# A change to a kernel

A Trainium2 kernel in raw Bass. Each change is traced through the code before it is run; then its result is given, and at the end why.

## The inputs

From the reference program:

~~~python
kernel_name = 'mk_gnn_resnorm_d1_gnn_r8_7d9113'
_drawn_inputs = setup_inputs
def setup_inputs(seed: int=0):
    np.random.seed(seed)
    _w = jnp.asarray
    def _rec_inputs():
        import jax
        import jax.numpy as jnp
        _gk = jax.random.key(seed)
        x = -0.000202 + 1 * jax.random.normal(jax.random.fold_in(_gk, 1), (6250, 128), jnp.float32)
        src = jax.random.randint(jax.random.fold_in(_gk, 2), (100000,), 0, 6250, jnp.int32)
        dst = jax.random.randint(jax.random.fold_in(_gk, 3), (100000,), 0, 6250, jnp.int32)
        _o = jnp.argsort(dst, stable=True)
        src = src[_o]
        dst = dst[_o]
        edge_attr_10 = 0.000254407 + 0.99978 * jax.random.normal(jax.random.fold_in(_gk, 11), (100000, 10), jnp.float32)
        return (x, src, dst, edge_attr_10)
    x, src, dst, edge_attr_10 = _rec_inputs()
    def _L0_gnn_setup():
        import jax, jax.numpy as jnp
        import numpy as np
        N_NODES = 6250
        N_EDGES = 100000
        NODE_DIM = 128
        EDGE_DIM = 10
        IN_DIM = 2 * NODE_DIM + EDGE_DIM
        BN_EPS = 1e-05
        key = jax.random.key(seed)
        ks = jax.random.split(key, 8)
        h = jax.random.normal(ks[0], (N_NODES, NODE_DIM), dtype=jnp.float32)
        edge_index = jax.random.randint(ks[1], (2, N_EDGES), 0, N_NODES, dtype=jnp.int64)
        edge_feat = jax.random.normal(ks[2], (N_EDGES, EDGE_DIM), dtype=jnp.float32)
        scale = 1.0 / np.sqrt(IN_DIM)
        gate_w = jax.random.normal(ks[3], (IN_DIM, NODE_DIM), dtype=jnp.float32) * scale
        gate_b = jax.random.normal(ks[4], (NODE_DIM,), dtype=jnp.float32) * scale
        cand_w = jax.random.normal(ks[5], (IN_DIM, NODE_DIM), dtype=jnp.float32) * scale
        cand_b = jax.random.normal(ks[6], (NODE_DIM,), dtype=jnp.float32) * scale
        bn_gamma = jnp.ones((NODE_DIM,), dtype=jnp.float32)
        bn_beta = jnp.zeros((NODE_DIM,), dtype=jnp.float32)
        return {'h': h, 'edge_index': edge_index, 'edge_feat': edge_feat, 'gate_w': gate_w, 'gate_b': gate_b, 'cand_w': cand_w, 'cand_b': cand_b, 'bn_gamma': bn_gamma, 'bn_beta': bn_beta}
    _L0_gnn_all = _L0_gnn_setup()
    _L0_gnn_in = {k: v for k, v in _L0_gnn_all.items() if k in ('gate_w', 'gate_b', 'cand_w', 'cand_b', 'bn_gamma', 'bn_beta')}
    del _L0_gnn_all
    return {'x': x, 'src': src, 'dst': dst, 'edge_attr_10': edge_attr_10, 'L0_gnn_gate_w': _L0_gnn_in['gate_w'], 'L0_gnn_gate_b': _L0_gnn_in['gate_b'], 'L0_gnn_cand_w': _L0_gnn_in['cand_w'], 'L0_gnn_cand_b': _L0_gnn_in['cand_b'], 'L0_gnn_bn_gamma': _L0_gnn_in['bn_gamma'], 'L0_gnn_bn_beta': _L0_gnn_in['bn_beta']}
def setup_inputs(seed=0):
    import zlib
    import numpy as np
    out = dict(_drawn_inputs(seed))
    spreads = {'L0_gnn_bn_gamma': (1.0, 0.2), 'L0_gnn_bn_beta': (0.0, 0.1)}
    factors = {'L0_gnn_gate_b': 8.0, 'L0_gnn_cand_b': 8.0}
    for name, (base, spread) in spreads.items():
        noise = np.random.default_rng([zlib.crc32(name.encode()), seed]).standard_normal(out[name].shape)
        drawn = base * np.exp(spread * noise) if base else spread * noise
        out[name] = jnp.asarray(drawn.astype(out[name].dtype))
    for name, factor in factors.items():
        out[name] = (out[name] * factor).astype(out[name].dtype)
    return out
~~~

## The kernel

This version passes the check below. Parts that the changes do not touch are left out, as marked.

~~~python
from contextlib import ExitStack
import concourse.bass as bass
from concourse import mybir
P = 128
ALU = mybir.AluOpType
ACT = mybir.ActivationFunctionType
F32 = mybir.dt.float32
BF16 = mybir.dt.bfloat16
I32 = mybir.dt.int32
U32 = mybir.dt.uint32
AX_X = mybir.AxisListType.X
BN_EPS = 1e-5
LN_EPS = 1e-5
def gnn_kernel(nc, x, src, dst, edge_attr, gate_w, gate_b, cand_w, cand_b, gamma, beta, out):
    N, D = x.shape
    E, A = edge_attr.shape
    D2 = 2 * D
    NB = -(-N // P)
    LAST = N - (NB - 1) * P
    assert D == P and NB % 2 == 1 and NB % 7 == 0
    CH = 17
    EP = -(-E // (P * 2 * CH)) * 2 * CH
    TAIL = E - (P - 1) * EP
# ... lines 24 to 31 stand in the diff
    tiles = (E + NB * (P - 1)) // P
    GROUPS = -(-tiles // (G * OHR)) * OHR
    T = GROUPS * G
    ITERS = GROUPS // OHR
    GROWS = G * P
# ... lines 37 to 39 left out
    FILL = 8
    FROWS = T // FILL
    NCH = 7
    CB = NB // NCH
    CW = CB * D
    with ExitStack() as ctx:
        def sb(name, shape, dt=F32):
            return ctx.enter_context(nc.sbuf_tensor(name, shape, dt))
        def psum(name, shape, dt=F32):
            return ctx.enter_context(nc.psum_tensor(name, shape, dt))
        def sem(name):
            return ctx.enter_context(nc.semaphore(name))
        records = nc.dram_tensor("records", [SPARE + GROWS * P // G, REC], F32, kind="Internal").ap()
        dst_table = nc.dram_tensor("dst_table", [NB * P, D2], F32, kind="Internal").ap()
        ident = sb("ident", [P, P])
        below = sb("below", [P, P])
        upto = sb("upto", [P, P])
        ones = sb("ones", [P, P])
        node_iota = sb("node_iota", [P, P])
        tile_iota = sb("tile_iota", [NB, T])
# ... lines 60 to 77 stand in the diff
        total_i = sb("total_i", [NB, 1], I32)
        block_tiles = sb("block_tiles", [NB, 1])
        block_end = sb("block_end", [NB, 1])
        tiles_below = sb("tiles_below", [NB, NB])
        begun = sb("begun", [NB, T])
# ... lines 83 to 100 stand in the diff
        parts = shared[:, 4 * GW:6 * GW].rearrange("p (s w) -> p s w", s=2)
# ... lines 102 to 109 stand in the diff
        node_rstd = sb("node_rstd", [P, NB])
        z_ps = psum("z_ps", [P, 2, GW])
# ... lines 112 to 117 stand in the diff
                S[n] = sem(n)
# ... lines 119 to 132 stand in the diff
         message_ready, summed, agg_added) = mk(
            "hot_ready", "turned", "hot_t_ready", "z_done", "z_added", "logs_ready", "parts_ready",
            "gate_ready", "message_ready", "summed", "agg_added")
        (xs_loaded, col_sum, mean_ready, centered, squared, sq_sum, var_ready, std_ready, f_neg, f_log, f_y,
         f_sq, f_rstd, f_out, out_stored, nstep) = mk(
            "xs_loaded", "col_sum", "mean_ready", "centered", "squared", "sq_sum", "var_ready", "std_ready", "f_neg",
            "f_log", "f_y", "f_sq", "f_rstd", "f_out", "out_stored", "nstep")
# ... lines 140 to 155 stand in the diff
        @block.sync
        def _(sp):
# ... lines 158 to 185 stand in the diff
            def load_records(base, u):
                g, r = base + u, u % RING
                after(sp, z_added, g - RING + 1)
                sp.dma_start(rec[:, r, :, :].rearrange("p j c -> p (j c)"),
                             rec_in[bass.ds(g, 1)].rearrange("g p w -> (g p) w")).then_inc(rec_loaded[r], 16)
            steps(sp, 0, load_records)
            sp.wait_ge(z_done, GROUPS)
            sp.dma_start(xs[:, 0:(NB - 1) * D].rearrange("p (b d) -> p b d", d=D),
                         x[0:(NB - 1) * P, :].rearrange("(b p) d -> p b d", p=P)).then_inc(xs_loaded, 16)
            sp.dma_start(xs[0:LAST, (NB - 1) * D:NB * D], x[(NB - 1) * P:N, :]).then_inc(xs_loaded, 16)
            for c in range(NCH):
                sp.wait_ge(f_out, c + 1)
                b0, b1 = c * CB, min((c + 1) * CB, NB - 1)
                sp.dma_start(out[b0 * P:b1 * P, :].rearrange("(b p) d -> p b d", p=P),
# ... lines 200 to 207 stand in the diff
                      allow_small_or_imprecise_dtypes=True).then_inc(consts_ready, 1)
            pool.iota(tile_iota[:, :], pattern=[[1, T]], base=0, channel_multiplier=0,
                      allow_small_or_imprecise_dtypes=True).then_inc(consts_ready, 1)
            pool.iota(pos[:, :], pattern=[[1, EP]], base=SPARE - TAIL, channel_multiplier=0,
                      allow_small_or_imprecise_dtypes=True).then_inc(consts_ready, 1)
            pool.memset(ones[:, :], 1.0).then_inc(consts_ready, 1)
            pool.memset(attr_t[:, :, :], 1.0).then_inc(consts_ready, 1)
            pool.wait_ge(consts_ready, 5)
            pool.affine_select(out=ident[:, :], in_=ones[:, :], compare_op=ALU.is_equal, fill=0.0, base=0,
                               pattern=[[-1, P]], channel_multiplier=1).then_inc(consts_ready, 1)
            pool.affine_select(out=below[:, :], in_=ones[:, :], compare_op=ALU.is_gt, fill=0.0, base=0,
# ... lines 219 to 228 stand in the diff
                            out=records, out_offset=bass.IndirectOffsetOnAxis(ap=stage_row[:, h, c:c + 1], axis=0),
                            in_=stage[:, h, c, :], in_offset=None).then_inc(scattered[h], 16)
            def gather(g, r, it):
                pool.wait_ge(rec_loaded[r], it)
                pool.sem_inc(taken_up, 1)
                for j in range(G):
                    pool.indirect_dma_start(
# ... lines 236 to 243 stand in the diff
        @block.scalar
        def _(act):
            for k, (w, b) in enumerate(((gate_w, gate_b), (cand_w, cand_b))):
                cols = slice(k * D, (k + 1) * D)
                act.dma_start(w_src[:, cols], w[0:D, :]).then_inc(weights_loaded, 16)
                act.dma_start(w_dst[:, cols], w[D:2 * D, :]).then_inc(weights_loaded, 16)
                act.dma_start(w_edge[0:A, cols], w[2 * D:2 * D + A, :]).then_inc(weights_loaded, 16)
                act.dma_start(w_edge[A:A + 1, cols], b.rearrange("(a d) -> a d", a=1)).then_inc(weights_loaded, 16)
            act.dma_start(gamma_row[:, 0:D], gamma.rearrange("(a d) -> a d", a=1)).then_inc(weights_loaded, 16)
            act.dma_start(gamma_row[:, D:D2], beta.rearrange("(a d) -> a d", a=1)).then_inc(weights_loaded, 16)
            act.wait_ge(cleared, 2)
# ... lines 255 to 283 stand in the diff
                stage_columns(k * CH, k % 2, k // 2)
            act.wait_ge(rows_ready, 2)
            with act.Fori(first_stages // 2, STAGES // 2) as i:
                for h in range(2):
                    stage_columns(i * (2 * CH) + h * CH, h, i)
            nc.scalar.preload_act_table_set("natural_log_exp_and_others")
            def step(base, u):
                s = base + u
                if live(base, u, 1):
                    act.wait_ge(turned, s)
# ... lines 294 to 300 stand in the diff
                    after(act, parts_ready, s - 4)
                    nc.scalar.activation(neg[:, b, :], z[:, b, :], ACT.Abs).then_inc(logs_ready, 1)
                    act.wait_ge(logs_ready, s * 3 - 8)
                    nc.scalar.activation(neg[:, b, :], neg[:, b, :], ACT.Exp, scale=-1.0).then_inc(logs_ready, 1)
                    act.wait_ge(logs_ready, s * 3 - 7)
                    nc.scalar.activation(neg[:, b, :], neg[:, b, :], ACT.Ln, bias=1.0).then_inc(logs_ready, 1)
                if live(base, u, 4):
                    b = (u - 4) % 2
                    act.wait_ge(parts_ready, s - 3)
                    gate = parts[:, b, :].rearrange("p (j d) -> p j d", d=D2)[:, :, 0:D]
                    nc.scalar.activation(gate, gate, ACT.Exp).then_inc(gate_ready, 1)
# ... lines 312 to 320 left out
            for c in range(NCH):
                part = sq[:, c * CW:(c + 1) * CW]
# ... lines 323 to 326 left out
            for c in range(NCH):
                part = sq[:, c * CW:(c + 1) * CW]
# ... lines 329 to 333 left out
        def _(dve):
            v = nc.vector
            v.memset(src_i[:, :], NB * P).then_inc(cleared, 1)
            v.memset(fill[:, :, :], 0.0).then_inc(nstep, 1)
            dve.wait_ge(nstep, 1)
            v.memset(fill[:, :, LO:LO + 1], -1.0).then_inc(cleared, 1)
            v.memset(dst_i[96:P, TAIL:EP], 0).then_inc(cleared, 1)
            v.memset(shared[96:P, TAIL * A:EP * A], 0.0).then_inc(cleared, 1)
            dve.wait_ge(src_loaded, 32)
            v.tensor_scalar(lo_i[:, :], src_i[:, :], P - 1, None, ALU.bitwise_and).then_inc(src_split, 1)
            v.tensor_scalar(row_i[:, :], src_i[:, :], 7, None, ALU.logical_shift_right).then_inc(src_split, 1)
            dve.wait_ge(src_split, 2)
            v.tensor_copy(lo_f[:, :], lo_i[:, :]).then_inc(src_split, 1)
# ... lines 347 to 357 stand in the diff
            v.tensor_copy(total_i[:, :], total_f[:, :]).then_inc(base_step, 1)
            dve.wait_ge(base_step, 2)
            v.tensor_scalar(total_i[:, :], total_i[:, :], 7, None, ALU.logical_shift_right).then_inc(base_step, 1)
            dve.wait_ge(base_step, 3)
            v.tensor_copy(block_tiles[:, :], total_i[:, :]).then_inc(base_step, 1)
            dve.wait_ge(base_step, 4)
            v.tensor_scalar(tiles_below[:, :], below[0:NB, 0:NB], block_tiles[:, 0:1], None, ALU.mult).then_inc(base_step, 1)
            dve.wait_ge(base_ps, 2)
            v.tensor_scalar(first[:, :], attr_ps[:, 256:256 + NB], float(P), -1.0, ALU.mult, ALU.add).then_inc(base_step, 1)
            v.tensor_copy(block_end[:, :], attr_ps[0:NB, 256 + NB:257 + NB]).then_inc(base_step, 1)
            dve.wait_ge(base_step, 7)
            v.tensor_tensor(first[:, :], first[:, :], attr_ps[:, 0:NB], ALU.add).then_inc(base_step, 1)
            v.tensor_scalar(begun[:, :], tile_iota[:, :], block_end[:, 0:1], None, ALU.is_ge).then_inc(base_step, 1)
# ... lines 371 to 387 stand in the diff
                v.tensor_scalar(lo_i[:, t0:t1], row_i[:, t0:t1], 7, G - 1, ALU.logical_shift_right, ALU.bitwise_and).then_inc(nstep, 1)
                v.tensor_scalar(row_i[:, t0:t1], row_i[:, t0:t1], 7 + GH, 7 + GH, ALU.logical_shift_right, ALU.logical_shift_left).then_inc(nstep, 1)
                dve.wait_ge(nstep, done + 6)
                v.tensor_tensor(row_i[:, t0:t1], row_i[:, t0:t1], src_i[:, t0:t1], ALU.bitwise_or).then_inc(nstep, 1)
                dve.wait_ge(nstep, done + 7)
# ... lines 393 to 399 stand in the diff
                    v.tensor_copy(gb[:, :], sum_ps[:, 0, 0:D2]).then_inc(gb_ready, 1)
            def step(base, u):
                s = base + u
                if live(base, u, 3):
                    r, b = (u - 3) % RING, (u - 3) % 2
                    dve.wait_ge(gathered[r], fills(base, u, 3, 16 * G))
                    dve.wait_ge(z_done, s - 2)
                    after(dve, parts_ready, s - 4)
                    v.tensor_tensor(z[:, b, :], z_ps[:, b, :], dst_rows[:, r, :, :].rearrange("p j d -> p (j d)"),
                                    ALU.add).then_inc(z_added, 1)
                if live(base, u, 0):
# ... lines 411 to 419 stand in the diff
                    after(dve, message_ready, s - 5)
                    for k, op in enumerate((ALU.min, ALU.max)):
                        def half(a):
                            return a[:, b, :].rearrange("p (j d) -> p j d", d=D2)[:, :, k * D:(k + 1) * D]
                        last = v.scalar_tensor_tensor(out=half(parts), in0=half(z), scalar=0.0, in1=half(neg), op0=op,
                                                      op1=ALU.add if k else ALU.subtract)
                    last.then_inc(parts_ready, 1)
                if live(base, u, 5):
                    b = (u - 5) % 2
                    dve.wait_ge(gate_ready, s - 4)
                    after(dve, summed, s - 6)
                    halves = parts[:, b, :].rearrange("p (j d) -> p j d", d=D2)
                    v.tensor_tensor(message[:, b, :].rearrange("p (j d) -> p j d", d=D), halves[:, :, 0:D],
                                    halves[:, :, D:D2], ALU.mult).then_inc(message_ready, 1)
                if live(base, u, 7):
                    dve.wait_ge(summed, s - 6)
                    for j in range(G):
                        at = nc.vector.value_load(tile_block[0:1, bass.ds((s - 7) * G + j, 1)], min_val=0, max_val=NB - 1)
                        after(dve, agg_added, (s - 7) * G + j)
                        part = agg[:, bass.ds(at * D, D)]
                        v.tensor_tensor(part, part, sum_ps[:, (u - 7) % 2, j * D:(j + 1) * D], ALU.add).then_inc(agg_added, 1)
            steps(dve, 7, step)
            dve.wait_ge(agg_added, T)
            base = 14
# ... lines 444 to 503 left out
            v.tensor_scalar(node_rstd[:, :], node_rstd[:, :], 1.0 / D, LN_EPS, ALU.mult, ALU.add).then_inc(f_rstd, 1)
# ... lines 505 to 508 left out
            for c in range(NCH):
                rb = node_rstd[:, c * CB:(c + 1) * CB]
                v.tensor_tensor(blocks(agg, c), blocks(agg, c), rb.unsqueeze(2).to_broadcast([P, CB, D]),
# ... lines 512 to 551 stand in the diff
                    pe.wait_ge(hot_ready, s)
# ... lines 553 to 559 stand in the diff
                    pe.wait_ge(hot_t_ready, s - 1)
                    after(pe, z_added, s - 3)
# ... lines 562 to 570 stand in the diff
                    after(pe, agg_added, (s - 7) * G)
                    o, b = (u - 6) % OHR, (u - 6) % 2
                    for j in range(G):
                        mm = pe.matmul(sum_ps[:, b, j * D:(j + 1) * D], hot[:, o, j * P:(j + 1) * P],
                                       message[:, b, j * D:(j + 1) * D], start=True, stop=True)
                    mm.then_inc(summed, 1)
# ... lines 577 to 605 left out
~~~

## The check

Each version is built for the chip and then run in the instruction-level simulator with its race detector on. The run must end, and the outputs must be finite and agree with the reference within bounds. A version can fail by a data race, a semaphore race, a deadlock, NaN or inf, wrong values, a read of memory that it has not written, or a refusal by the build. The simulator fills memory that was never written with NaN and refuses most reads of bytes that still belong to an earlier tile.

## Change 1, to the kernel above

~~~diff
--- before.py
+++ after.py
@@ -24,8 +24,11 @@
     assert 0 < TAIL <= EP
     STAGES = EP // CH
     COLS = [(0, 6 * CH), (6 * CH, EP)]
-    REC = A + 2
-    LO, DST = A, A + 1
+    K = 6 * A
+    LO = K // 2
+    DST = LO + 1
+    REC = DST + 1
+    KB = K + 3
     G = 4
     RING = 4
     OHR = 8
@@ -60,18 +63,18 @@
         w_src = sb("w_src", [P, D2])
         w_dst = sb("w_dst", [P, D2])
         w_edge = sb("w_edge", [A + 1, D2])
+        w_parts = sb("w_parts", [A + 1, 3, D2], BF16)
+        w_stack = sb("w_stack", [KB, D2], BF16)
+        ident_bf = sb("ident_bf", [P, P], BF16)
+        minus_ident = sb("minus_ident", [P, P], BF16)
         gamma_row = sb("gamma_row", [1, D2])
         gb = sb("gb", [P, D2])
-        src_i = sb("src_i", [P, EP], I32)
-        dst_i = sb("dst_i", [P, EP], I32)
-        lo_i = sb("lo_i", [P, EP], I32)
-        lo_f = sb("lo_f", [P, EP])
+        ranking = sb("ranking", [P, 7 * EP])
+        def rank_buf(k, dt=F32):
+            return ranking[:, k * EP:(k + 1) * EP] if dt is F32 else ranking[:, k * EP:(k + 1) * EP].bitcast(dt)
+        src_i, dst_i, lo_i, row_i = (rank_buf(k, I32) for k in range(4))
+        lo_f, pos, spare = (rank_buf(k) for k in (4, 5, 6))
         hi_f = sb("hi_f", [P, EP], BF16)
-        eq = sb("eq", [P, EP], mybir.dt.int16)
-        eqb = sb("eqb", [P, EP], BF16)
-        cum = sb("cum", [P, EP])
-        pos = sb("pos", [P, EP])
-        row_i = sb("row_i", [P, EP], I32)
         count = sb("count", [P, NB])
         first = sb("first", [P, NB])
         total_f = sb("total_f", [NB, 1])
@@ -83,18 +86,21 @@
         tile_block = sb("tile_block", [1, T], I32)
         stage = sb("stage", [P, 2, CH, REC])
         stage_row = sb("stage_row", [P, 2, CH], I32)
-        fill = sb("fill", [P, FROWS, REC])
-        x_in = sb("x_in", [P, 2, D])
+        x_in = sb("x_in", [P, RING, D])
         x_t = sb("x_t", [P, 2, D])
-        src_table = sb("src_table", [P, NB * D2])
-        dst_out = sb("dst_out", [P, 2, D2])
+        src_parts = sb("src_parts", [P, NB * 3 * D2], BF16)
+        dst_out = sb("dst_out", [P, RING, D2])
         shared = sb("shared", [P, EP * A])
         attr = shared[:, :].rearrange("p (t a) -> p t a", a=A)
         rec = sb("rec", [P, RING, G, REC])
-        dst_rows = sb("dst_rows", [P, RING, G, D2])
+        assert RING * G * D2 <= 7 * EP
+        dst_rows = ranking[:, 0:RING * G * D2].rearrange("p (r j d) -> p r j d", r=RING, j=G)
         hot = sb("hot", [P, OHR, G * P])
-        hot_t = sb("hot_t", [P, 2, G * P])
-        attr_t = sb("attr_t", [A + 1, 2, G * P])
+        assert FROWS * REC + 2 * D2 <= OHR * G * P
+        fill = hot[:, :, :].rearrange("p u n -> p (u n)")[:, 0:FROWS * REC].rearrange("p (r c) -> p r c", c=REC)
+        src_rest = hot[:, :, :].rearrange("p u n -> p (u n)")[:, OHR * G * P - 2 * D2:].rearrange("p (b d) -> p b d", b=2)
+        hot_t = sb("hot_t", [P, 2, G * P], BF16)
+        attr_t = sb("attr_t", [KB, 2, G * P], BF16)
         GW = G * D2
         z = shared[:, 0:2 * GW].rearrange("p (s w) -> p s w", s=2)
         neg = shared[:, 2 * GW:4 * GW].rearrange("p (s w) -> p s w", s=2)
@@ -102,8 +108,13 @@
         message = shared[:, 6 * GW:7 * GW].rearrange("p (s w) -> p s w", s=2)
         assert 7 * GW <= EP * A
         agg = sb("agg", [P, NB * D])
-        xs = src_table[:, 0:NB * D]
-        sq = src_table[:, NB * D:2 * NB * D]
+        assert 6 * EP <= NB * D
+        eq = agg[:, 0:3 * EP // 2].bitcast(mybir.dt.int16).rearrange("p (k t) -> p k t", k=3)
+        eqb = agg[:, 3 * EP // 2:3 * EP].bitcast(BF16).rearrange("p (k t) -> p k t", k=3)
+        cum = agg[:, 3 * EP:6 * EP].rearrange("p (k t) -> p k t", k=3)
+        BUF = (0, 1, 0, 1, 0, 1, 2)
+        xs = src_parts[:, 0:2 * NB * D].bitcast(F32)
+        sq = src_parts[:, 2 * NB * D:4 * NB * D].bitcast(F32)
         mean = sb("mean", [P, D])
         rstd = sb("rstd", [P, D])
         node_mean = sb("node_mean", [P, NB])
@@ -112,6 +123,12 @@
         hot_ps = psum("hot_ps", [P, G * P])
         attr_ps = psum("attr_ps", [P, G * P])
         sum_ps = psum("sum_ps", [P, 2, G * D])
+        def src_ps(b):
+            return z_ps[:, b, 0:D2]
+        def dst_ps(b):
+            return z_ps[:, b, 512:512 + D2]
+        def src_part(nb, k):
+            return src_parts[:, bass.ds(nb * (3 * D2) + k * D2, D2)]
         S = {}
         def mk(*names):
             for n in names:
@@ -119,14 +136,17 @@
             return [S[n] for n in names]
         (src_loaded, dst_loaded, attr_loaded, weights_loaded, consts_ready, seq_done) = mk(
             "src_loaded", "dst_loaded", "attr_loaded", "weights_loaded", "consts_ready", "seq_done")
-        (cleared, src_split, counted, ranked, rows_ready, base_ps, base_step) = mk(
-            "cleared", "src_split", "counted", "ranked", "rows_ready", "base_ps", "base_step")
-        (filled, staged, taken_up, tile_blocks_ready, gb_ps, gb_ready) = mk(
-            "filled", "staged", "taken_up", "tile_blocks_ready", "gb_ps", "gb_ready")
+        (cleared, src_split, counted, rows_ready, base_ps, base_step) = mk(
+            "cleared", "src_split", "counted", "rows_ready", "base_ps", "base_step")
+        (filled, taken_up, tile_blocks_ready, gb_ps, gb_ready) = mk(
+            "filled", "taken_up", "tile_blocks_ready", "gb_ps", "gb_ready")
         scattered = [sem(f"scattered{i}") for i in range(2)]
-        x_loaded = [sem(f"x_loaded{i}") for i in range(2)]
-        dst_stored = [sem(f"dst_stored{i}") for i in range(2)]
-        (x_turned, x_t_ready, table_ps, table_out) = mk("x_turned", "x_t_ready", "table_ps", "table_out")
+        x_loaded = [sem(f"x_loaded{i}") for i in range(RING)]
+        dst_stored = [sem(f"dst_stored{i}") for i in range(RING)]
+        (x_turned, x_t_ready, maps_done, src_read, dst_read, rest_ready, middle_ready, low_ready) = mk(
+            "x_turned", "x_t_ready", "maps_done", "src_read", "dst_read", "rest_ready", "middle_ready", "low_ready")
+        (eq_done, scan_done, placed, idents_ready, w_split, w_stacked, attr_ps_ready, parts_staged) = mk(
+            "eq_done", "scan_done", "placed", "idents_ready", "w_split", "w_stacked", "attr_ps_ready", "parts_staged")
         rec_loaded = [sem(f"rec_loaded{i}") for i in range(RING)]
         gathered = [sem(f"gathered{i}") for i in range(RING)]
         (hot_ready, turned, hot_t_ready, z_done, z_added, logs_ready, parts_ready, gate_ready,
@@ -140,16 +160,20 @@
         def after(eng, semaphore, value):
             if not isinstance(value, int) or value > 0:
                 eng.wait_ge(semaphore, value)
-        def steps(eng, lag, step):
-            for u in range(OHR):
-                step(0, u)
-            with eng.Fori(1, ITERS) as it:
-                for u in range(OHR):
-                    step(it * OHR, u)
-            for u in range(lag):
-                step(GROUPS, u)
-        def live(base, u, lag):
-            return not isinstance(base, int) or 0 <= base + u - lag < GROUPS
+        U = OHR
+        def steps(eng, lag, step, count=GROUPS, peeled=1, between=()):
+            for it in range(peeled):
+                for u in range(U):
+                    step(it * U, u)
+                if it < len(between):
+                    between[it]()
+            with eng.Fori(peeled, count // U) as it:
+                for u in range(U):
+                    step(it * U, u)
+            for u in range(count % U + lag):
+                step(count - count % U, u)
+        def live(base, u, lag, count=GROUPS):
+            return not isinstance(base, int) or 0 <= base + u - lag < count
         def fills(base, u, lag, inc):
             return base * (inc // RING) + ((u - lag) // RING + 1) * inc
         block = ctx.enter_context(nc.Block())
@@ -158,28 +182,32 @@
             sp.wait_ge(cleared, 1)
             sp.dma_start(src_i[0:P - 1, :], src[0:(P - 1) * EP].rearrange("(p t) -> p t", t=EP)).then_inc(src_loaded, 16)
             sp.dma_start(src_i[P - 1:P, 0:TAIL], src[(P - 1) * EP:E].rearrange("(p t) -> p t", p=1)).then_inc(src_loaded, 16)
-            def table_block(nb, b, rows=P):
-                after(sp, x_turned, nb - 1)
-                sp.dma_start(x_in[0:rows, b, :], x[bass.ds(nb * P, rows), :]).then_inc(x_loaded[b], 16)
-            def table_store(nb, b):
-                sp.wait_ge(table_out, nb * 2 + 2)
-                sp.dma_start(dst_table[bass.ds(nb * P, P), :], dst_out[:, b, :]).then_inc(dst_stored[b], 16)
-            table_block(0, 0)
-            table_block(1, 1)
-            sp.wait_ge(cleared, 4)
-            sp.dma_start(dst_i[0:P - 1, :], dst[0:(P - 1) * EP].rearrange("(p t) -> p t", t=EP)).then_inc(dst_loaded, 16)
-            sp.dma_start(dst_i[P - 1:P, 0:TAIL], dst[(P - 1) * EP:E].rearrange("(p t) -> p t", p=1)).then_inc(dst_loaded, 16)
-            sp.dma_start(shared[0:P - 1, :], edge_attr[0:(P - 1) * EP, :].rearrange("(p t) a -> p (t a)", t=EP)).then_inc(attr_loaded, 16)
-            sp.dma_start(shared[P - 1:P, 0:TAIL * A], edge_attr[(P - 1) * EP:E, :].rearrange("(p t) a -> p (t a)", p=1)).then_inc(attr_loaded, 16)
-            with sp.Fori(0, (NB - 3) // 2) as i:
-                table_block(i * 2 + 2, 0)
-                table_store(i * 2, 0)
-                table_block(i * 2 + 3, 1)
-                table_store(i * 2 + 1, 1)
-            table_block(NB - 1, 0, LAST)
-            table_store(NB - 3, 0)
-            table_store(NB - 2, 1)
-            table_store(NB - 1, 0)
+            def load_block(base, u):
+                nb, r = base + u, u % RING
+                rows = LAST if isinstance(nb, int) and nb == NB - 1 else P
+                after(sp, x_turned, nb - RING + 1)
+                sp.dma_start(x_in[0:rows, r, :], x[bass.ds(nb * P, rows), :]).then_inc(x_loaded[r], 16)
+            def store_block(base, u):
+                nb, r = base + u - 6, (u - 6) % RING
+                sp.wait_ge(dst_read, nb + 1)
+                sp.dma_start(dst_table[bass.ds(nb * P, P), :], dst_out[:, r, :]).then_inc(dst_stored[r], 16)
+            def load_rest():
+                sp.wait_ge(cleared, 4)
+                sp.dma_start(shared[0:P - 1, :], edge_attr[0:(P - 1) * EP, :].rearrange("(p t) a -> p (t a)", t=EP)).then_inc(attr_loaded, 16)
+                sp.dma_start(shared[P - 1:P, 0:TAIL * A], edge_attr[(P - 1) * EP:E, :].rearrange("(p t) a -> p (t a)", p=1)).then_inc(attr_loaded, 16)
+                sp.dma_start(dst_i[0:P - 1, :], dst[0:(P - 1) * EP].rearrange("(p t) -> p t", t=EP)).then_inc(dst_loaded, 16)
+                sp.dma_start(dst_i[P - 1:P, 0:TAIL], dst[(P - 1) * EP:E].rearrange("(p t) -> p t", p=1)).then_inc(dst_loaded, 16)
+            def blocks_step(base, u):
+                if live(base, u, 0, NB):
+                    load_block(base, u)
+                if live(base, u, 6, NB):
+                    store_block(base, u)
+            steps(sp, 6, blocks_step, NB, 1, (load_rest,))
+            sp.wait_ge(w_split, 5)
+            for n, k in enumerate((0, 1, 2, 0, 1, 0)):
+                sp.dma_start(w_stack[n * A:(n + 1) * A, :], w_parts[0:A, k, :]).then_inc(w_stacked, 16)
+            for k in range(3):
+                sp.dma_start(w_stack[K + k:K + k + 1, :], w_parts[A:A + 1, k, :]).then_inc(w_stacked, 16)
             for i in range(2):
                 sp.wait_ge(scattered[i], 16 * EP // 2)
             rec_in = records[0:SPARE, :].rearrange("(g p j) c -> g p (j c)", p=P, j=G)
@@ -200,8 +228,6 @@
                              agg[:, b0 * D:b1 * D].rearrange("p (b d) -> p b d", d=D)).then_inc(out_stored, 16)
             sp.dma_start(out[(NB - 1) * P:N, :], agg[0:LAST, (NB - 1) * D:NB * D]).then_inc(out_stored, 16)
             sp.wait_ge(out_stored, 16 * (NCH + 1))
-            for b in range(2):
-                sp.wait_ge(dst_stored[b], 16 * ((NB + 1 - b) // 2))
         @block.gpsimd
         def _(pool):
             pool.iota(node_iota[:, :], pattern=[[1, P]], base=0, channel_multiplier=0,
@@ -219,10 +245,29 @@
                                pattern=[[1, P]], channel_multiplier=-1).then_inc(consts_ready, 1)
             pool.affine_select(out=upto[:, :], in_=ones[:, :], compare_op=ALU.is_ge, fill=0.0, base=0,
                                pattern=[[1, P]], channel_multiplier=-1).then_inc(consts_ready, 1)
+            pool.wait_ge(weights_loaded, 160)
+            pool.tensor_copy(w_parts[:, 0, :], w_edge[:, :]).then_inc(w_split, 1)
+            pool.wait_ge(w_split, 1)
+            pool.tensor_tensor(w_edge[:, :], w_edge[:, :], w_parts[:, 0, :], ALU.subtract).then_inc(w_split, 1)
+            pool.wait_ge(w_split, 2)
+            pool.tensor_copy(w_parts[:, 1, :], w_edge[:, :]).then_inc(w_split, 1)
+            pool.wait_ge(w_split, 3)
+            pool.tensor_tensor(w_edge[:, :], w_edge[:, :], w_parts[:, 1, :], ALU.subtract).then_inc(w_split, 1)
+            pool.wait_ge(w_split, 4)
+            pool.tensor_copy(w_parts[:, 2, :], w_edge[:, :]).then_inc(w_split, 1)
+            def split_table(base, u):
+                s = base + u
+                if live(base, u, 2, NB):
+                    pool.wait_ge(src_read, s - 1)
+                    pool.tensor_tensor(src_rest[:, u % 2, :], src_rest[:, u % 2, :], src_part(s - 2, 0), ALU.subtract).then_inc(rest_ready, 1)
+                if live(base, u, 3, NB):
+                    pool.wait_ge(middle_ready, s - 2)
+                    pool.tensor_tensor(src_part(s - 3, 2), src_rest[:, (u - 3) % 2, :], src_part(s - 3, 1), ALU.subtract).then_inc(low_ready, 1)
+            steps(pool, 3, split_table, NB)
             pool.wait_ge(filled, 16 * FILL)
             with pool.Fori(0, STAGES // 2) as i:
                 for h in range(2):
-                    pool.wait_ge(staged, i * 8 + (h * 4 + 4))
+                    pool.wait_ge(parts_staged, i * 6 + (h * 3 + 3))
                     pool.sem_inc(taken_up, 1)
                     for c in range(CH):
                         pool.indirect_dma_start(
@@ -236,8 +281,8 @@
                         out=dst_rows[:, r, j, :], out_offset=None, in_=dst_table,
                         in_offset=bass.IndirectOffsetOnAxis(ap=rec[:, r, j, DST:DST + 1].bitcast(I32), axis=0),
                     ).then_inc(gathered[r], 16)
-            for b in range(2):
-                pool.wait_ge(dst_stored[b], 16 * ((NB + 1 - b) // 2))
+            for r in range(RING):
+                pool.wait_ge(dst_stored[r], 16 * ((NB - r - 1) // RING + 1))
             with pool.Fori(0, GROUPS // RING) as it:
                 for r in range(RING):
                     gather(it * RING + r, r, it * 16 + 16)
@@ -255,29 +300,43 @@
             rec_fill = records[0:SPARE, :].rearrange("(i p r) c -> i p (r c)", p=P, r=FROWS)
             for i in range(FILL):
                 act.dma_start(rec_fill[i], fill[:, :, :].rearrange("p r c -> p (r c)")).then_inc(filled, 16)
-            def evacuate(nb, b, stored, rows=P):
-                act.wait_ge(x_turned, nb + 1)
-                nc.scalar.copy(x_t[:, b, 0:rows], hot_ps[:, b * P:b * P + rows]).then_inc(x_t_ready, 1)
-                act.wait_ge(table_ps, nb + 1)
-                nc.scalar.copy(src_table[:, bass.ds(nb * D2, D2)], z_ps[:, b, 0:D2]).then_inc(table_out, 1)
-                after(act, dst_stored[b], stored)
-                nc.scalar.copy(dst_out[:, b, :], z_ps[:, b, 512:512 + D2]).then_inc(table_out, 1)
-            evacuate(0, 0, 0)
-            evacuate(1, 1, 0)
-            with act.Fori(1, (NB - 1) // 2) as i:
-                evacuate(i * 2, 0, i * 16)
-                evacuate(i * 2 + 1, 1, i * 16)
-            evacuate(NB - 1, 0, NB // 2 * 16, LAST)
+            def evacuate(base, u):
+                s = base + u
+                if live(base, u, 0, NB):
+                    rows = LAST if isinstance(s, int) and s == NB - 1 else P
+                    b = u % 2
+                    act.wait_ge(x_turned, s + 1)
+                    after(act, maps_done, s - 1)
+                    nc.scalar.copy(x_t[:, b, 0:rows], sum_ps[:, b, 0:rows]).then_inc(x_t_ready, 1)
+                if live(base, u, 2, NB):
+                    nb, b, r = s - 2, u % 2, (u - 2) % RING
+                    act.wait_ge(maps_done, s - 1)
+                    after(act, low_ready, s - 3)
+                    nc.scalar.copy(src_rest[:, b, :], src_ps(b))
+                    nc.scalar.copy(src_part(nb, 0), src_ps(b)).then_inc(src_read, 1)
+                    if live(base, u, 2 + RING, NB + RING):
+                        act.wait_ge(dst_stored[r], fills(base, u, 2 + RING, 16))
+                    nc.scalar.copy(dst_out[:, r, :], dst_ps(b)).then_inc(dst_read, 1)
+                if live(base, u, 3, NB):
+                    act.wait_ge(rest_ready, s - 2)
+                    nc.scalar.copy(src_part(s - 3, 1), src_rest[:, (u - 3) % 2, :]).then_inc(middle_ready, 1)
+            steps(act, 3, evacuate, NB)
             act.wait_ge(dst_loaded, 32)
-            act.wait_ge(attr_loaded, 32)
+            stage_bf = stage[:, :, :, :].bitcast(BF16)
             def stage_columns(t0, h, i):
                 after(act, scattered[h], i * (16 * CH))
                 cols = bass.ds(t0, CH)
-                nc.scalar.copy(stage[:, h, :, 0:A], attr[:, cols, :]).then_inc(staged, 1)
-                nc.scalar.copy(stage[:, h, :, LO:LO + 1].rearrange("p t c -> p (t c)"), lo_f[:, cols]).then_inc(staged, 1)
-                nc.scalar.copy(stage[:, h, :, DST:DST + 1].bitcast(I32).rearrange("p t c -> p (t c)"),
-                               dst_i[:, cols]).then_inc(staged, 1)
-                nc.scalar.copy(stage_row[:, h, :], row_i[:, cols]).then_inc(staged, 1)
+                def part(first, copies, value):
+                    act.wait_ge(attr_ps_ready, value)
+                    nc.scalar.copy(stage_bf[:, h, :, first * A:(first + copies) * A].rearrange("p t (k a) -> p t k a", a=A),
+                                   (attr_ps, hot_ps)[h][:, 0:CH * A].rearrange("p (t a) -> p t a", a=A).unsqueeze(2)
+                                   .to_broadcast([P, CH, copies, A])).then_inc(parts_staged, 1)
+                part(0, 3, i * 6 + (3 * h + 1))
+                nc.scalar.copy(stage[:, h, :, LO:LO + 1].rearrange("p t c -> p (t c)"), lo_f[:, cols])
+                nc.scalar.copy(stage[:, h, :, DST:DST + 1].bitcast(I32).rearrange("p t c -> p (t c)"), dst_i[:, cols])
+                nc.scalar.copy(stage_row[:, h, :], row_i[:, cols])
+                part(3, 2, i * 6 + (3 * h + 2))
+                part(5, 1, i * 6 + (3 * h + 3))
             act.wait_ge(rows_ready, 1)
             first_stages = COLS[0][1] // CH
             for k in range(first_stages):
@@ -294,7 +353,7 @@
                     after(act, z_done, s - 2)
                     b = (u - 1) % 2
                     nc.scalar.copy(hot_t[:, b, :], hot_ps[:, :])
-                    nc.scalar.copy(attr_t[0:A, b, :], attr_ps[0:A, :]).then_inc(hot_t_ready, 1)
+                    nc.scalar.copy(attr_t[0:K, b, :], attr_ps[0:K, :]).then_inc(hot_t_ready, 1)
                 if live(base, u, 3):
                     b = (u - 3) % 2
                     act.wait_ge(z_added, s - 2)
@@ -347,11 +406,17 @@
             v.tensor_copy(hi_f[:, :], row_i[:, :]).then_inc(src_split, 1)
             dve.wait_ge(src_split, 4)
             dve.wait_ge(consts_ready, 8)
-            with dve.Fori(0, NB) as b:
-                v.tensor_scalar(eqb[:, :], hi_f[:, :], node_iota[:, bass.ds(b, 1)], 0.0, ALU.is_equal, ALU.add,
-                                accum_out=count[:, bass.ds(b, 1)]).then_inc(counted, 1)
-                dve.wait_ge(counted, b + 1)
-            v.memset(agg[:, :], 0.0).then_inc(nstep, 1)
+            v.tensor_copy(ident_bf[:, :], ident[:, :]).then_inc(idents_ready, 1)
+            v.tensor_scalar(minus_ident[:, :], ident[:, :], -1.0, None, ALU.mult).then_inc(idents_ready, 1)
+            def count_seven(b0):
+                for k in range(7):
+                    b = b0 + k
+                    after(dve, counted, b - 1 if k else b)
+                    v.tensor_scalar(eqb[:, BUF[k], :], hi_f[:, :], node_iota[:, bass.ds(b, 1)], 0.0, ALU.is_equal, ALU.add,
+                                    accum_out=count[:, bass.ds(b, 1)]).then_inc(counted, 1)
+            count_seven(0)
+            with dve.Fori(1, NB // 7) as i:
+                count_seven(i * 7)
             dve.wait_ge(base_ps, 1)
             v.tensor_scalar(total_f[:, :], attr_ps[0:NB, NB:NB + 1], float(P - 1), None, ALU.add).then_inc(base_step, 1)
             dve.wait_ge(base_step, 1)
@@ -371,17 +436,27 @@
             dve.wait_ge(base_step, 9)
             for n, (t0, t1) in enumerate(COLS):
                 w = t1 - t0
-                with dve.Fori(0, NB) as b:
-                    v.tensor_scalar(eq[:, t0:t1], hi_f[:, t0:t1], node_iota[:, bass.ds(b, 1)], None,
-                                    ALU.is_equal).then_inc(ranked, 1)
-                    dve.wait_ge(ranked, b * 4 + (n * NB * 4 + 1))
-                    v.tensor_tensor_scan(cum[:, t0:t1], eq[:, t0:t1], eq[:, t0:t1], first[:, bass.ds(b, 1)],
-                                         ALU.add, ALU.bypass).then_inc(ranked, 1)
-                    dve.wait_ge(ranked, b * 4 + (n * NB * 4 + 2))
-                    v.tensor_scalar(first[:, bass.ds(b, 1)], cum[:, t1 - 1:t1], 0.0, None, ALU.add).then_inc(ranked, 1)
-                    v.copy_predicated(pos[:, t0:t1], eq[:, t0:t1], cum[:, t0:t1]).then_inc(ranked, 1)
-                    dve.wait_ge(ranked, b * 4 + (n * NB * 4 + 4))
-                done = n * 6
+                def equal(b, k):
+                    v.tensor_scalar(eq[:, k, t0:t1], hi_f[:, t0:t1], node_iota[:, bass.ds(b, 1)], None,
+                                    ALU.is_equal).then_inc(eq_done, 1)
+                def place_seven(b0):
+                    for k in range(7):
+                        b, m = b0 + k, BUF[k]
+                        dve.wait_ge(eq_done, b + (n * (NB + 1) + 1))
+                        v.tensor_tensor_scan(cum[:, m, t0:t1], eq[:, m, t0:t1], eq[:, m, t0:t1], first[:, bass.ds(b, 1)],
+                                             ALU.add, ALU.bypass).then_inc(scan_done, 1)
+                        after(dve, placed, b + n * NB)
+                        equal(b + 1, BUF[(k + 1) % 7])
+                        dve.wait_ge(scan_done, b + (n * NB + 1))
+                        v.tensor_scalar(first[:, bass.ds(b, 1)], cum[:, m, t1 - 1:t1], 0.0, None, ALU.add)
+                        v.copy_predicated(pos[:, t0:t1], eq[:, m, t0:t1], cum[:, m, t0:t1]).then_inc(placed, 1)
+                equal(0, 0)
+                if n == 0:
+                    place_seven(0)
+                with dve.Fori(1 - n, NB // 7) as i:
+                    place_seven(i * 7)
+                dve.wait_ge(placed, (n + 1) * NB)
+                done = n * 6 - 1
                 v.tensor_copy(row_i[:, t0:t1], pos[:, t0:t1]).then_inc(nstep, 1)
                 dve.wait_ge(nstep, done + 3)
                 v.tensor_scalar(src_i[:, t0:t1], row_i[:, t0:t1], P - 1, GH, ALU.bitwise_and, ALU.logical_shift_left).then_inc(nstep, 1)
@@ -393,7 +468,8 @@
                 v.tensor_tensor(row_i[:, t0:t1], row_i[:, t0:t1], lo_i[:, t0:t1], ALU.bitwise_or).then_inc(nstep, 1)
                 dve.wait_ge(nstep, done + 8)
                 dve.sem_inc(rows_ready, 1)
-                if n == 0:
+                if n == 1:
+                    v.memset(agg[:, :], 0.0).then_inc(nstep, 1)
                     dve.wait_ge(base_ps, 3)
                     v.tensor_scalar(tile_block[:, :].rearrange("p (k t) -> p k t", k=2), sum_ps[0:1, :, 0:T // 2], float(NB - 1), None, ALU.min).then_inc(tile_blocks_ready, 1)
                     dve.wait_ge(gb_ps, 1)
@@ -411,9 +487,10 @@
                     r = u % RING
                     dve.wait_ge(rec_loaded[r], fills(base, u, 0, 16))
                     after(dve, summed, s - OHR + 1)
-                    v.tensor_tensor(hot[:, u, :].rearrange("p (j n) -> p j n", n=P),
-                                    node_iota[:, :].unsqueeze(1).to_broadcast([P, G, P]),
-                                    rec[:, r, :, LO:LO + 1].to_broadcast([P, G, P]), ALU.is_equal).then_inc(hot_ready, 1)
+                    for j in range(G):
+                        last = v.tensor_scalar(hot[:, u, j * P:(j + 1) * P], node_iota[:, :], rec[:, r, j, LO:LO + 1], None,
+                                               ALU.is_equal)
+                    last.then_inc(hot_ready, 1)
                 if live(base, u, 4):
                     b = (u - 4) % 2
                     dve.wait_ge(logs_ready, s * 3 - 9)
@@ -512,40 +589,67 @@
                                 ALU.mult).then_inc(f_out, 1)
         @block.tensor
         def _(pe):
-            def tables(nb, b, loads, rows=P):
-                pe.wait_ge(x_loaded[b], loads)
-                after(pe, x_t_ready, nb - 1)
-                pe.transpose(hot_ps[:, b * P:b * P + rows], x_in[0:rows, b, :], ident[0:rows, 0:rows]).then_inc(x_turned, 1)
-                pe.wait_ge(x_t_ready, nb + 1)
-                after(pe, table_out, nb * 2 - 2)
-                pe.matmul(z_ps[:, b, 0:D2], x_t[:, b, :], w_src[:, :], start=True, stop=True)
-                pe.matmul(z_ps[:, b, 512:512 + D2], x_t[:, b, :], w_dst[:, :], start=True, stop=True).then_inc(table_ps, 1)
+            def tables(base, u):
+                s = base + u
+                if live(base, u, 0, NB):
+                    r, b = u % RING, u % 2
+                    rows = LAST if isinstance(s, int) and s == NB - 1 else P
+                    pe.wait_ge(x_loaded[r], fills(base, u, 0, 16))
+                    after(pe, x_t_ready, s - 1)
+                    pe.transpose(sum_ps[:, b, 0:rows], x_in[0:rows, r, :], ident[0:rows, 0:rows]).then_inc(x_turned, 1)
+                if live(base, u, 1, NB):
+                    b = (u - 1) % 2
+                    pe.wait_ge(x_t_ready, s)
+                    after(pe, src_read, s - 2)
+                    after(pe, dst_read, s - 2)
+                    pe.matmul(src_ps(b), x_t[:, b, :], w_src[:, :], start=True, stop=True)
+                    pe.matmul(dst_ps(b), x_t[:, b, :], w_dst[:, :], start=True, stop=True).then_inc(maps_done, 1)
+            def edges_before():
+                pe.wait_ge(counted, NB)
+                pe.matmul(attr_ps[:, 0:NB], below[:, :], count[:, :], start=True, stop=True)
+                pe.matmul(attr_ps[0:NB, NB:NB + 1], count[:, :], ones[:, 0:1], start=True, stop=True).then_inc(base_ps, 1)
+            def tiles_before():
+                pe.wait_ge(base_step, 5)
+                pe.matmul(attr_ps[:, 256:256 + NB], ones[0:NB, :], tiles_below[:, :], start=True, stop=True)
+                pe.matmul(attr_ps[0:NB, 256 + NB:257 + NB], upto[0:NB, 0:NB], block_tiles[:, :], start=True, stop=True).then_inc(base_ps, 1)
+            def prefixes():
+                edges_before()
+                tiles_before()
             pe.wait_ge(consts_ready, 8)
+            pe.wait_ge(idents_ready, 2)
             pe.wait_ge(weights_loaded, 160)
-            tables(0, 0, 16)
-            tables(1, 1, 16)
-            with pe.Fori(1, NB // 4) as i:
-                tables(i * 2, 0, i * 16 + 16)
-                tables(i * 2 + 1, 1, i * 16 + 16)
-            pe.wait_ge(counted, NB)
-            pe.matmul(attr_ps[:, 0:NB], below[:, :], count[:, :], start=True, stop=True)
-            pe.matmul(attr_ps[0:NB, NB:NB + 1], count[:, :], ones[:, 0:1], start=True, stop=True).then_inc(base_ps, 1)
-            pe.wait_ge(base_step, 5)
-            pe.matmul(attr_ps[:, 256:256 + NB], ones[0:NB, :], tiles_below[:, :], start=True, stop=True)
-            pe.matmul(attr_ps[0:NB, 256 + NB:257 + NB], upto[0:NB, 0:NB], block_tiles[:, :], start=True, stop=True).then_inc(base_ps, 1)
+            steps(pe, 1, tables, NB, 2, (lambda: None, prefixes))
             pe.wait_ge(base_step, 9)
+            pe.wait_ge(x_t_ready, NB)
             for k in range(2):
                 mm = pe.matmul(sum_ps[0:1, k, 0:T // 2], ones[0:NB, 0:1], begun[:, k * (T // 2):(k + 1) * (T // 2)],
                                start=True, stop=True)
             mm.then_inc(base_ps, 1)
-            with pe.Fori(NB // 4, (NB - 1) // 2) as i:
-                tables(i * 2, 0, i * 16 + 16)
-                tables(i * 2 + 1, 1, i * 16 + 16)
-            tables(NB - 1, 0, 16 * (NB // 2 + 1), LAST)
+            stage_bf = stage[:, :, :, :].bitcast(BF16)
+            def split_columns(h, i):
+                to = (attr_ps, hot_ps)[h][:, 0:CH * A]
+                for k in range(3):
+                    if k:
+                        pe.wait_ge(parts_staged, i * 6 + (h * 3 + k))
+                    else:
+                        after(pe, parts_staged, i * 6 + (h * 3 - 3))
+                    mm = pe.matmul(to, ident[:, :], shared[:, bass.ds(i * (2 * CH * A) + h * CH * A, CH * A)], start=True,
+                                   stop=k == 0)
+                    for n in range(k):
+                        mm = pe.matmul(to, minus_ident[:, :], stage_bf[:, h, :, 3 * n * A:(3 * n + 1) * A], start=False,
+                                       stop=n == k - 1)
+                    mm.then_inc(attr_ps_ready, 1)
+            pe.wait_ge(attr_loaded, 32)
+            for h in range(2):
+                split_columns(h, 0)
+            with pe.Fori(1, STAGES // 2) as i:
+                for h in range(2):
+                    split_columns(h, i)
             pe.wait_ge(tile_blocks_ready, 1)
             pe.matmul(sum_ps[:, 0, 0:D2], ones[0:1, :], gamma_row[:, :], start=True, stop=True).then_inc(gb_ps, 1)
             pe.wait_ge(gb_ready, 1)
-            pe.wait_ge(table_out, 2 * NB)
+            pe.wait_ge(low_ready, NB)
+            pe.wait_ge(w_stacked, 144)
             def step(base, u):
                 s = base + u
                 if live(base, u, 1):
@@ -553,7 +657,8 @@
                     after(pe, hot_t_ready, s - 1)
                     for j in range(G):
                         pe.transpose(hot_ps[:, j * P:(j + 1) * P], hot[:, (u - 1) % OHR, j * P:(j + 1) * P], ident[:, :])
-                        mm = pe.transpose(attr_ps[0:A, j * P:(j + 1) * P], rec[:, (u - 1) % RING, j, 0:A], ident[:, :])
+                        mm = pe.matmul(attr_ps[0:K, j * P:(j + 1) * P], rec[:, (u - 1) % RING, j, 0:LO].bitcast(BF16), ident_bf[:, :],
+                                       start=True, stop=True)
                     mm.then_inc(turned, 1)
                 if live(base, u, 2):
                     b = (u - 2) % 2
@@ -562,9 +667,10 @@
                     for j in range(G):
                         at = nc.tensor.value_load(tile_block[0:1, bass.ds((s - 2) * G + j, 1)], min_val=0, max_val=NB - 1)
                         to = z_ps[:, b, j * D2:(j + 1) * D2]
-                        pe.matmul(to, attr_t[:, b, j * P:(j + 1) * P], w_edge[:, :], start=True, stop=False)
-                        mm = pe.matmul(to, hot_t[:, b, j * P:(j + 1) * P], src_table[:, bass.ds(at * D2, D2)],
-                                       start=False, stop=True)
+                        pe.matmul(to, attr_t[:, b, j * P:(j + 1) * P], w_stack[:, :], start=True, stop=False)
+                        for k in range(3):
+                            mm = pe.matmul(to, hot_t[:, b, j * P:(j + 1) * P],
+                                           src_parts[:, bass.ds(at * (3 * D2) + k * D2, D2)], start=False, stop=k == 2)
                     mm.then_inc(z_done, 1)
                 if live(base, u, 6):
                     pe.wait_ge(message_ready, s - 5)
~~~

### Trace

1. Hunks in order.
   - Constants: K=60, LO=30, DST=31, REC=32, KB=63.
   - Buffers: `w_parts`, `w_stack`, `ident_bf` and `minus_ident` are new. `ranking` holds seven EP buffers. `fill` and `src_rest` lie in `hot`, `dst_rows` in `ranking`, `eq`/`eqb`/`cum` in `agg`, and `xs`/`sq` in `src_parts`.
   - PSUM: `src_ps`/`dst_ps` in `z_ps`; x transposes move to `sum_ps`; attribute splits use `attr_ps` and `hot_ps`.
   - `steps` and `live` gain count, peel and between.
   - SP: block ring of four, `load_rest`, nine `w_stack` DMAs; the final `dst_stored` waits go.
   - Pool: weight split, `split_table`, new waits.
   - ACT: `evacuate`, `stage_columns`.
   - DVE: counting, placing, `nstep` base, `agg` memset moved, `hot` built per j.
   - PE: tables, prefixes, `split_columns`, bf16 matmuls.

2. Sizes. N=6250 gives NB=49, LAST=106. EP=23*34=782, TAIL=686, STAGES=46. tiles=829, GROUPS=208, T=832, FROWS=104.

3. SBUF bytes per partition.
   - Five [P,P] constants 2560, `tile_iota` 3328, three weights 3072, new weight and identity buffers 2560, `gamma_row` and `gb` 2048: 13568.
   - `ranking` 21896 and `hi_f` 1564: 37028.
   - `count`, `first`, the small ones, `tiles_below`, `begun` 3932: 40960.
   - `tile_block` 3328, `stage` 4352, `stage_row` 136, `x_in` 2048, `x_t` 1024: 51848.
   - `src_parts` 75264, `dst_out` 4096, `shared` 31280: 162488.
   - `rec` 2048, `hot` 16384, `hot_t` and `attr_t` 4096, `agg` 25088, means 1416: 211520.
   - The Trainium skill's SBUF page leaves about 208 KiB. The margin is about 1,300; rounding each tensor to 32 bytes costs about 320. It fits, narrowly. PSUM stays at 4+1+1+2 banks.

4. Overlay bounds. `fill` takes 3328 elements of `hot`; `src_rest` starts at 3584, so they are disjoint. `dst_rows` needs 4096 of 5474. `eq` ends at 1173, `eqb` at 2346, `cum` at 4692, below 6272. `xs` and `sq` need 25088 of 37632 bf16 elements.

5. Does the x ring hold? SP `after(sp, x_turned, nb - RING + 1)`: block 4 waits for 1, the turn of block 0. PE waits `fills(base, u, 0, 16)`: block 48 gives 192+16=208, thirteen loads. The tail runs `step(48,u)`, so LAST applies only to integer nb=48. Transposes write `sum_ps` bank s%2 after `x_t_ready` s-1, the copy of block s-2. Maps write `z_ps` after `src_read` and `dst_read` s-2, the release of block s-3. Columns 106 to 127 of `x_t` hold block 46, finite and unused.

6. `dst_out` ring: block 4 (u=6) waits 16 on slot 0; block 6 (base 8, u=0) waits 32-16=16 on slot 2; block 8 waits 32 on slot 0. All equal the prior stores. SP's store at step 6 needs `dst_read` 1, which ACT gives at its step 2, so no cycle. Pool waits 13, 12, 12, 12 stores; these replace the removed SP waits.

7. `src_rest` chain. ACT writes block s-2 after `low_ready` s-3, the low part of block s-4 in the same buffer. Pool subtracts after `src_read` s-1, ACT rounds after `rest_ready` s-2, Pool makes low after `middle_ready` s-2. At ACT step s, block s-4's middle was made at step s-1, so Pool can proceed. The tail u=0..3 covers blocks 46 to 48. Each wait has its producer earlier. GpSimd operands are all SBUF.

8. Could DVE overwrite `src_rest` too early? It lies in `hot[:, 7, :]`. At u=7 DVE has waited for `z_done` 5, and PE reaches that only past `pe.wait_ge(low_ready, NB)`. `fill` is protected by Pool's `filled` wait ahead of every scatter.

9. Counting: BUF 0,1,0,1,0,1,2. Block b waits `counted` b-1, so the writer two back is finished; at k=0 it waits b. The wrap from k=6 (buffer 2) to buffer 0 last used at k=4 is safe.

10. Placing: per n, `eq_done` grows by 50, and the wait b+n*50+1 names `equal(b)`. `equal(b+1)` waits `placed` b, freeing block b-1's mask. Scan b overwrites `cum` of b-2, covered by the wait made in trip b-1. `first` is rewritten after `scan_done` b+1. `pos` writes follow `placed` b. The last `equal(49)` reads column 49 of `node_iota`, which exists, and its result is unused. Seven times seven is 49.

11. `nstep`: fill 1, row copy 2, and done=-1 gives done+3=2. Three more make 5, then 6 and 7. n=1: done=5, copy 8, end 13. The `agg` memset makes 14, matching `base = 14`.

12. The `agg` memset has lost its direct wait. Is the first add ordered after it? The later `tile_block` write raises `tile_blocks_ready`, PE answers with `gb_ps`, and DVE waits for it. The vector FIFO puts the memset ahead of that write, so it is ordered. The trailing `eq` write is older than the last `placed`.

13. PE start: peels 0..15, then `counted` 49 and `base_step` 5, both from DVE, which needs only src data and constants. The third prefix waits `x_t_ready` 49 before taking `sum_ps`. No cycle with SP, ACT or Pool, which merely stall.

14. `split_columns`: for (i,h), k=0 waits parts_staged 6i+3h-3, the previous use of that bank; k=1 waits 6i+3h+1, k=2 waits 6i+3h+2. ACT waits the matching `attr_ps_ready`. The subtracted slices are 0:10 and 30:40, high and middle. `attr_ps` was last read by DVE at `base_step` 8, and PE waited for 9. `shared` is loaded or zeroed in full, so no NaN meets the identity. The `to` operand is [P,170] while the moving one is [P,17,10]; element counts agree. The Trainium skill does not say whether the builder compares ranks.

15. LO, DST and row copies carry no increment, but later ACT copies do, in FIFO order; Pool waits 6i+3h+3. Loading the next half waits `scattered[h]`.

16. Values: stage order high three times, middle twice, low once meets weight parts 0,1,2,0,1,0. Rows 60 to 62 of `attr_t` keep the 1.0 memset and meet the bias parts. Nine DMAs give 144. Three bf16 parts of each table value sum to near fp32, and one-hot is exact in bf16. `rec[..., 0:LO].bitcast(BF16)` is [128,60]; the plain matmul writes fp32.

17. Hand-over to the main loop: `z_ps` needs the last `dst_read`; ACT's middle copy of block 48 follows it in the FIFO and leads to `low_ready` 49. `hot_ps` is reused only after `hot_ready`, which follows the scatters and therefore parts_staged 138. `dst_rows` overwrites `ranking` only after all scatters, which follow every ACT read of `lo_f`, `dst_i` and `row_i`. The per-j `tensor_scalar` takes a legal [P,1] scalar.

18. Weighing. No fault was followed to an end. The remaining risks are the narrow SBUF margin and a builder check on operand rank in the split. The riskiest new access is the `agg` memory shared by masks, scans and sums, closed by `dve.wait_ge(placed, (n + 1) * NB)` and the `gb_ps` wait. The forecast is a pass.

Verdict before the run: it passes the check (chance of passing: 77 in 100).

### Result

The version passed the check.

## Why change 1 passed

A near version failed with a data race:

~~~text
PsumBankConflict: PSUM bank conflict (core 0): Activation READ(hot_ps) and the earlier PE WRITE(hot_ps) both use PSUM bank 4, partitions 0-31, and nothing orders them: the earlier instruction is PE instruction #2 and engine Activation is only synchronized with PE instructions through #1.
Prior Instruction I-3910 :  PE Matmult wait:S[x_loaded1]>=16 out=[dt.float32@hot_ps_set+128:[[512, 128], [1, 128]]] in=[dt.float32@ident_set:[[128, 128], [1, 128]], dt.float32@x_in_set+128:[[512, 128], [1, 128]]] start_tensor_calc=True stop_tensor_calc=True is_transpose=True tile_size=(128, 128) tile_position=(0, 0)  update:S[x_turned]++1
[cut]
~~~

From that version to this one:

~~~diff
--- before.py
+++ after.py
@@ -308,5 +308,5 @@
                     act.wait_ge(x_turned, s + 1)
                     after(act, maps_done, s - 1)
-                    nc.scalar.copy(x_t[:, b, 0:rows], hot_ps[:, b * P:b * P + rows]).then_inc(x_t_ready, 1)
+                    nc.scalar.copy(x_t[:, b, 0:rows], sum_ps[:, b, 0:rows]).then_inc(x_t_ready, 1)
                 if live(base, u, 2, NB):
                     nb, b, r = s - 2, u % 2, (u - 2) % RING
@@ -330,5 +330,5 @@
                     act.wait_ge(attr_ps_ready, value)
                     nc.scalar.copy(stage_bf[:, h, :, first * A:(first + copies) * A].rearrange("p t (k a) -> p t k a", a=A),
-                                   attr_ps[:, h * 256:h * 256 + CH * A].rearrange("p (t a) -> p t a", a=A).unsqueeze(2)
+                                   (attr_ps, hot_ps)[h][:, 0:CH * A].rearrange("p (t a) -> p t a", a=A).unsqueeze(2)
                                    .to_broadcast([P, CH, copies, A])).then_inc(parts_staged, 1)
                 part(0, 3, i * 6 + (3 * h + 1))
@@ -597,5 +597,5 @@
                     pe.wait_ge(x_loaded[r], fills(base, u, 0, 16))
                     after(pe, x_t_ready, s - 1)
-                    pe.transpose(hot_ps[:, b * P:b * P + rows], x_in[0:rows, r, :], ident[0:rows, 0:rows]).then_inc(x_turned, 1)
+                    pe.transpose(sum_ps[:, b, 0:rows], x_in[0:rows, r, :], ident[0:rows, 0:rows]).then_inc(x_turned, 1)
                 if live(base, u, 1, NB):
                     b = (u - 1) % 2
@@ -621,4 +621,5 @@
             steps(pe, 1, tables, NB, 2, (lambda: None, prefixes))
             pe.wait_ge(base_step, 9)
+            pe.wait_ge(x_t_ready, NB)
             for k in range(2):
                 mm = pe.matmul(sum_ps[0:1, k, 0:T // 2], ones[0:NB, 0:1], begun[:, k * (T // 2):(k + 1) * (T // 2)],
@@ -627,5 +628,5 @@
             stage_bf = stage[:, :, :, :].bitcast(BF16)
             def split_columns(h, i):
-                to = attr_ps[:, h * 256:h * 256 + CH * A]
+                to = (attr_ps, hot_ps)[h][:, 0:CH * A]
                 for k in range(3):
                     if k:
~~~

The easiest place to break was the two-deep x turn. In `tables`, PE waits only `after(pe, x_t_ready, s - 1)`, so it may transpose block s while ACT still copies block s-1. The passing version writes `sum_ps[:, b, 0:rows]` and reads the same slice. `sum_ps` is [P, 2, 512] fp32, so each b has its own 2 KiB bank; the block that shares the bank is s-2, whose copy that wait covers.

The near version put both halves in `hot_ps[:, b * P:b * P + rows]`, columns of one bank. In its message the write I-3910 is block 1's transpose at `hot_ps_set+128`, waiting on `x_loaded1`. ACT is synchronized only through PE #1, so its read is likely block 0's copy, released by `x_turned` 1. The columns differ but the bank is the same. The message gives the rule (same bank and partitions, nothing ordering the two engines), and the Trainium skill's PSUM page agrees, reads included.

The other hunks belong to the same repair. `pe.wait_ge(x_t_ready, NB)` stands ahead of the two `begun` matmuls into `sum_ps`, whose banks the turns now use; the last `tables` step already waits for the same count. `(attr_ps, hot_ps)[h]` gives the two split halves a bank each, where `h * 256` had put both in `attr_ps`; no run shows that second conflict alone.

On a chip. No chip run of this version is shown, and a pass in the simulator leaves that open.

The trace in hindsight. The forecast was right. Step 5 decided it: `sum_ps` bank s%2 is rewritten only after the copy of block s-2. Steps 13 and 14 add the `x_t_ready` 49 wait and the separate split banks. Step 18 nevertheless named the `agg` overlay the riskiest access, not these banks.

Step 7 is false where it says "The tail u=0..3 covers blocks 46 to 48". With s = 48 to 51, the `s - 3` part starts at block 45, so middle and low parts cover 45 to 48; only the `s - 2` part starts at 46. Its conclusion stands. Step 13 is incomplete where it says that DVE "needs only src data and constants": `base_step` 5 also needs `base_ps` 1, which PE's own `edges_before` raises before that wait, so there is still no cycle.

The pass settles two open doubts for the checker: the SBUF total of 211520 bytes fits, and the builder accepts a [P, 170] output with a [P, 17, 10] moving operand.

To carry over. When a pipelined step lets PE write one half of a double buffer while another engine reads the other, check that the halves lie in different PSUM banks, and that any later user of those banks waits for the last read.
